# A change to a kernel

A Trainium2 kernel in raw Bass. Each change is traced through the code before it is run; then its result is given, and at the end why.

## The inputs

The reference program's inputs, by name, type and shape:

~~~text
x: float32 [2, 1024, 256]
ctx_768: float32 [2, 64, 192]
L0_attn_Wqkv: float32 [768, 256]
L0_attn_Wout: float32 [256, 256]
L0_attn_Wpos: float32 [16, 4]
L0_attn_coeffs: float32 [4, 101]
L0_xattn_w_q: float32 [256, 1024]
L0_xattn_w_k: float32 [192, 1024]
L0_xattn_w_v: float32 [192, 1024]
L0_xattn_w_out: float32 [1024, 256]
L0_xattn_b_out: float32 [256]
L0_ffn_w_gate_w: float32 [256, 8]
L0_ffn_w_gate_b: float32 [8]
L0_ffn_W1: float32 [8, 256, 64]
L0_ffn_b1: float32 [8, 64]
L0_ffn_W2: float32 [8, 64, 256]
L0_ffn_b2: float32 [8, 256]
~~~

## The kernel

This version passes the check below. Parts that the changes do not touch are left out, as marked.

~~~python
from contextlib import ExitStack
import concourse.bass as bass
from concourse import mybir
F32 = mybir.dt.float32
BF16 = mybir.dt.bfloat16
U32 = mybir.dt.uint32
I32 = mybir.dt.int32
ALU = mybir.AluOpType
ACT = mybir.ActivationFunctionType
AX = mybir.AxisListType
P = 128
B, S, D = 2, 1024, 256
TPB = S // P
NT = B * TPB
TOK = B * S
CC = D // P
H, DH = 16, 16
SCALE = DH ** -0.5
RES, TAPS, NF = 128, 101, 4
LINE = 2 * S
SLAB = S + (TPB - 1) * P
XH, XD = 16, 64
KV, DC = 64, 192
XSCALE = XD ** -0.5
HKV = XH * KV
NK = XH * XD // P
E, SUB = 8, 64
NM = E * SUB // P
TOPK, KSEL = 2, S // 2
LN_EPS, DEN_EPS = 1e-5, 1e-6
SHIFT_ROW = 6 * DH
STACK = SHIFT_ROW + 1
AHEAD = 5
UNITS = 4
STEPS = H // 2
TILES = UNITS * TPB
FACTOR_TILES = 2
ESLAB = S + (FACTOR_TILES - 1) * P
ASLAB = SLAB - FACTOR_TILES * P
LOW_SUM = 2.0 ** -80
HALF = TPB // 2
FPOS = 1
BANKS = 8
XBUF = 5
FIN_AT, TURN_AT = 3, 5
UMARGIN = 1.05
Q_ROWS = {1: [(0, 1, 1), (4, 2, 1)], 2: [(1, 2, 2)], 3: [(2, 1, 1)]}
K_ROWS = {1: [(0, 3, 1)], 2: [(3, 2, 1)], 3: [(5, 1, 1)]}
class Counter:
    def __init__(self, eng, sem):
        self.eng, self.sem, self.n = eng, sem, 0
    def __call__(self, ins):
        self.n += 1
        ins.then_inc(self.sem, 1)
        self.eng.wait_ge(self.sem, self.n)
def decoder_layer(nc, x, ctx_in, w_qkv, w_o, w_pos, coeffs, xw_q, xw_k, xw_v, xw_o, xb_o,
                  gate_w, gate_b, ffn_w1, ffn_b1, ffn_w2, ffn_b2, out):
    with ExitStack() as stack:
        def sb(name, shape, dt=F32):
            return stack.enter_context(nc.sbuf_tensor(name, shape, dt))
        def sem(name):
            return stack.enter_context(nc.semaphore(name))
        ps = stack.enter_context(nc.psum_tensor("ps", [P, BANKS, 512], F32))
        xt = sb("xt", [P, NT, D])
        xn = sb("xn", [P, 2, 4, D])
        lnT = sb("lnT", [P, CC, TOK])
        o_all = sb("o_all", [P, NT, (H + 1) * DH])
        lnTr = o_all[:, :, :].rearrange("p a b -> p (a b)")[:, 0:CC * TOK].rearrange("p (c t) -> p c t", c=CC)
        big = sb("big", [P, NT * H * 32])
        v_all = big[:, :].rearrange("p (t h d) -> p t h d", t=NT, h=H)
# ... lines 71 to 99 left out
        def cut(region, at, shape, dt=F32):
            n = 1
            for s in shape[1:]:
                n *= s
            n = n * (2 if dt == BF16 else 4) // 4
            v = region[0:shape[0], at:at + n]
            if dt != F32:
                v = v.bitcast(dt)
            if len(shape) == 3:
                v = v.rearrange("p (a b) -> p a b", b=shape[2])
            if len(shape) == 4:
                v = v.rearrange("p (a b c) -> p a b c", b=shape[2], c=shape[3])
            return v, at + n
        ring_f = ring[:, :, :].rearrange("p a b -> p (a b)")
        xvw_f = xvw[:, :, :, :].rearrange("p a b c -> p (a b c)")
        onehot, at = cut(ring_f, 0, [P, LINE])
        parts_q, at = cut(ring_f, at, [P, 2, 3, TOK], BF16)
        line_sb, at = cut(ring_f, 0, [P, 512])
        eline_sb, at = cut(ring_f, at, [P, 512])
        bound_sb, _ = cut(ring_f, at, [H, TOK], BF16)
        w_nat, at = cut(xvw_f, 0, [P, 6, D])
        wo_nat, at = cut(xvw_f, at, [P, CC, D])
        wq_nat, at = cut(big, 0, [P, CC, XH * XD])
        wqT, at = cut(big, at, [P, NK, D])
        wk_nat, at = cut(big, at, [P, 2, XH * XD])
        wv_nat, at = cut(big, at, [P, 2, XH * XD])
        xwo, at = cut(side, 0, [P, NK, D])
        kbd, at = cut(side, at, [P, B * NK, P])
        vbd, at = cut(side, at, [P, B * NK, P])
        parts_k, _ = cut(side, 0, [P, 2, 3, TOK], BF16)
        parts = (parts_q, parts_k)
        ctx_nat, at = cut(side, at, [P, DC])
        ctxT, at = cut(side, at, [P, 2, P])
        ramp, at = cut(side, at, [TAPS, RES])
        ceff, at = cut(side, at, [TAPS, H])
        bias_h, at = cut(side, at, [H, RES])
        biasT, at = cut(side, at, [RES, 32])
        coef_sb, at = cut(side, at, [NF, TAPS])
        wposT, at = cut(side, at, [NF, H])
        norm_sel, at = cut(side, at, [P, 2, 32], BF16)
        assert at <= 7936
        v_st_f = v_st[:, :, :, :].rearrange("p a b c -> p (a b c)")
        sq, _ = cut(v_st_f, 0, [P, 4, 512], BF16)
        resid, _ = cut(xn[:, :, :, :].rearrange("p a b c -> p (a b c)"), 0, [P, 4, 512])
        slab = side[:, 0:2 * ASLAB].rearrange("p (a b) -> p a b", a=2)
        st_q = side[:, 2 * ASLAB:2 * ASLAB + 4 * 512].bitcast(BF16).rearrange("p (a b) -> p a b", a=UNITS)
        st_k = side[:, 2 * ASLAB + 4 * 512:2 * ASLAB + 8 * 512].bitcast(BF16).rearrange("p (a b) -> p a b", a=UNITS)
        eslab, _ = cut(lnT[:, :, :].rearrange("p a b -> p (a b)"), 0, [P, 2, ESLAB])
        slab_g = side[:, 0:SLAB]
        xp, at = cut(ring_f, 0, [P, XBUF, HKV])
        xpT, at = cut(ring_f, at, [P, 3, HKV])
        w1, at = cut(side, 0, [P, CC, E * SUB])
        w2, at = cut(side, at, [P, NM, D])
        b2x, at = cut(side, at, [P, B, D])
        pick, at = cut(side, at, [P, B * NM, P], BF16)
        sel_b, at = cut(side, at, [P, S], BF16)
        block8, at = cut(side, at, [P, P], BF16)
        digits, at = cut(side, at, [P, 10], U32)
        gates, at = cut(side, at, [P, 4, NT * E])
        expw, at = cut(side, at, [P, E])
        sel_f, at = cut(side, at, [P, S])
        assert at <= 7936
        gT, at = cut(ring_f, 0, [P, 512])
        rrep, at = cut(ring_f, at, [P, TPB, P])
        rr, at = cut(ring_f, at, [P, S])
        junk, at = cut(ring_f, at, [P, S])
        above, at = cut(ring_f, at, [P, S])
        prefix, at = cut(ring_f, at, [P, S])
        o_out, _ = cut(xn[:, :, :, :].rearrange("p a b c -> p (a b c)"), 0, [P, 4, 2 * D])
        d_q = nc.dram_tensor("d_q", (7, H * DH, TOK), BF16, kind="Internal").ap()
        d_k = nc.dram_tensor("d_k", (7, H * DH, TOK), BF16, kind="Internal").ap()
        d_line = nc.dram_tensor("d_line", (H, LINE), F32, kind="Internal").ap()
        d_max = nc.dram_tensor("d_max", (2, S), BF16, kind="Internal").ap()
        d_eline = nc.dram_tensor("d_eline", (H, LINE), F32, kind="Internal").ap()
        small_in, x_in = sem("small_in"), [sem(f"x_in{g}") for g in range(4)]
        w_in, xw_in, xwo_in, ffn_in = sem("w_in"), sem("xw_in"), sem("xwo_in"), sem("ffn_in")
        const_ready, gw_zeroed, gate_in = sem("const_ready"), sem("gw_zeroed"), sem("gate_in")
        dve_step, act_step, pool_step = sem("dve_step"), sem("act_step"), sem("pool_step")
        job_done, act_took, dve_took = sem("job_done"), sem("act_took"), sem("dve_took")
        ln_done = sem("ln_done")
        part1_done, resid_done, part2_done, sq_done, part3_done = (
            sem("part1_done"), sem("resid_done"), sem("part2_done"), sem("sq_done"), sem("part3_done"))
        parts_out, line_out, bound_out = sem("parts_out"), sem("line_out"), sem("bound_out")
        kmax_done, v_zeroed = sem("kmax_done"), sem("v_zeroed")
        EXP_LINE = 8
        PARTS_OUT = sum(2 * len(runs) for rows in (Q_ROWS, K_ROWS) for runs in rows.values())
        stack_in = [sem(f"stack_in{u}") for u in range(UNITS)]
        slab_in = [sem(f"slab_in{h}") for h in range(2)]
        eslab_in = [sem(f"eslab_in{h}") for h in range(2)]
        qk_done, add_done, exp_done, fexp_done, factor_done, pv_done = (
            sem("qk_done"), sem("add_done"), sem("exp_done"), sem("fexp_done"), sem("factor_done"), sem("pv_done"))
        heads_out, turned, finished, v_staged = sem("heads_out"), sem("turned"), sem("finished"), sem("v_staged")
        attn_step, load_go, stage_go = sem("attn_step"), sem("load_go"), sem("stage_go")
        bo_added, centred, xexp_done, xrecip_done, xprob_done = (
            sem("bo_added"), sem("centred"), sem("xexp_done"), sem("xrecip_done"), sem("xprob_done"))
        rrep_done, digit_asked, chosen, out_done = sem("rrep_done"), sem("digit_asked"), sem("chosen"), sem("out_done")
        worst_done, worst_turned, general_known = sem("worst_done"), sem("worst_turned"), sem("general_known")
        g_rows, g_in, g_v, g_qk, g_add, g_max, g_maxout, g_row, g_exp, g_pv, g_heads, g_turned, g_fin, g_step = (
            sem(f"general_{n}") for n in "rows in v qk add max maxout row exp pv heads turned fin step".split())
        stored = [sem(f"stored{i}") for i in range(4)]
        ffn_const, gcentred, gexp_done = sem("ffn_const"), sem("gcentred"), sem("gexp_done")
        jobs = []
        def turns(name, g):
            return [(name, (g, c), "act") for c in range(CC)]
        jobs += [("wT", n, "act") for n in range(3)] + [("woT", 0, "act")]
        for g in range(4):
            jobs += turns("lnT", g) + [("lnTr", (g, c), "dve") for c in range(CC)]
            jobs += {0: [("ceff", 0, "dve"), ("bias", 0, "dve"), ("biasT", 0, "dve"), ("ctxT", 0, "act")],
                     1: [("line", 0, "dve")] + [("kT", n, "act") for n in range(2)] + [("vT", n, "dve") for n in range(2)],
                     2: [("wqT", n, "act") for n in range(4)] + [("xa", n, "act") for n in range(4)],
                     3: [("xa", n, "act") for n in range(4, 8)] + [("xvw", n, "dve") for n in range(8)]}[g]
        proj_order = [(half, n, e) for half in (1, 0) for n in range(4) for e in range(2)]
        for i, (half, n, e) in enumerate(proj_order):
            jobs.append(("proj", (half, n, e), "dve"))
            if e == 1 and i > 1:
                jobs.append(("norm", i // 2 - 1, "dve" if i // 2 - 1 < 4 else "act"))
        jobs.append(("norm", 7, "act"))
        jobs += [("v", n, "act") for n in range(NT // 2)]
        TURN_LAG, OUT_LAG = 3, 4
# ... lines 219 to 233 left out
        for kind, k in plan:
# ... lines 235 to 259 left out
        def taken(eng, j):
            who = jobs[j][2]
            eng.wait_ge(took[who], sum(k[2] == who for k in jobs[:j + 1]))
        def bank(j):
            return ps[:, j % BANKS, :]
        def job(pe, name, key):
            j = index[name, key]
            if j >= BANKS:
                taken(pe, j - BANKS)
            return bank(j)
        def result(eng, name, key):
            j = index[name, key]
            eng.wait_ge(job_done, j + 1)
            return bank(j)
        def after(eng, name, key):
            eng.wait_ge(job_done, index[name, key] + 1)
        lnr_at = [(g // 2) * S + 512 * (1 - g % 2) for g in range(4)]
        slot_of = [g % 3 for g in range(TILES)]
        pv_pos = [h + k for h in range(0, TILES, HALF) for k in (0, 2, 3, FPOS)]
        rank = {g: i for i, g in enumerate(pv_pos)}
        FACTORS, ADDS = TILES // HALF, TILES - TILES // HALF
        key_tile = [(2, 0, 3, 4, 5, 1, 6, 7)[g % TPB] for g in range(TILES)]
        def is_factor(g):
            return g % HALF == FPOS
        def factors_to(g):
            return (g + HALF - FPOS) // HALF
        def slot_before(g):
            k = g - 1
            while slot_of[k % TILES] != slot_of[g % TILES]:
                k -= 1
            return k
        def read_out(eng, it, g):
            if is_factor(g):
                eng.wait_ge(fexp_done, it * FACTORS + factors_to(g))
            else:
                eng.wait_ge(add_done, it * ADDS + (g + 1 - factors_to(g)))
        def ring_free(eng, it, g):
            eng.wait_ge(pv_done, it * TILES + rank[g] + 1)
        block = stack.enter_context(nc.Block())
        @block.sync
        def _(sp):
            sp.dma_start(w_nat, w_qkv.rearrange("(a p) c -> p a c", p=P)).then_inc(w_in, 16)
            sp.dma_start(wo_nat, w_o.rearrange("(a p) c -> p a c", p=P)).then_inc(w_in, 16)
            for g in range(4):
                sp.dma_start(xt[:, 4 * g:4 * g + 4, :],
                             x.rearrange("b (t p) c -> p (b t) c", p=P)[:, 4 * g:4 * g + 4, :]).then_inc(x_in[g], 16)
            for w_sb, w in ((wk_nat, xw_k), (wv_nat, xw_v)):
                sp.dma_start(w_sb[:, 0, :], w[0:P, :]).then_inc(xw_in, 16)
                sp.dma_start(w_sb[0:DC - P, 1, :], w[P:DC, :]).then_inc(xw_in, 16)
            sp.dma_start(wq_nat, xw_q.rearrange("(a p) n -> p a n", p=P)).then_inc(xw_in, 16)
            sp.dma_start(xwo, xw_o.rearrange("(k p) n -> p k n", p=P)).then_inc(xwo_in, 16)
            taken(sp, index["line", 0])
            for n in range(4):
                sp.dma_start(d_line[:, n * 512:(n + 1) * 512], line_sb[32 * n:32 * n + H, :]).then_inc(line_out, 16)
            sp.wait_ge(act_step, EXP_LINE)
            for n in range(4):
                sp.dma_start(d_eline[:, n * 512:(n + 1) * 512], eline_sb[32 * n:32 * n + H, :]).then_inc(line_out, 16)
            for half, rows, dst in ((1, K_ROWS, d_k), (0, Q_ROWS, d_q)):
                sp.wait_ge(part3_done, 8 * (2 - half))
                for e in range(2):
                    for part, runs in rows.items():
                        for first, n, step in runs:
                            to = dst[first:first + step * (n - 1) + 1:step, e * P:(e + 1) * P, :].rearrange("r q t -> q r t")
                            frm = parts[half][:, e, part - 1, :].unsqueeze(1).broadcast_to([P, n, TOK])
                            sp.dma_start(to, frm).then_inc(parts_out, 16)
            taken(sp, index["norm", 7])
            sp.dma_start(d_q[6].rearrange("(h r) t -> h r t", r=DH)[:, 0, :], bound_sb).then_inc(bound_out, 16)
            sp.wait_ge(line_out, 16 * 8)
            sp.wait_ge(parts_out, 16 * PARTS_OUT)
            sp.wait_ge(bound_out, 16)
            def load_products(head, u, b, done):
                for dst, src in ((st_q, d_q), (st_k, d_k)):
                    v = bass.AP(tensor=src.tensor, offset=head * (DH * TOK) + b * S,
                                ap=[[H * DH * TOK, 6], [TOK, DH], [1, S]])
                    sp.dma_start(dst[0:SHIFT_ROW, u, :], v).then_inc(done, 16)
            def load_stack(head, u):
                load_products(head, u, u % 2, stack_in[u])
                v = bass.AP(tensor=d_q.tensor, offset=6 * H * DH * TOK + head * (DH * TOK) + (u % 2) * S,
                            ap=[[TOK, 1], [1, S]])
                sp.dma_start(st_q[SHIFT_ROW:STACK, u, :], v).then_inc(stack_in[u], 16)
            def load_slab(dst, src, head, at, n, done):
                v = bass.AP(tensor=src.tensor, offset=head * LINE + at, ap=[[1, P], [1, n]])
                sp.dma_start(dst, v).then_inc(done, 16)
            for u in range(UNITS):
                load_stack(u // 2, u)
                if u % 2 == 0:
                    load_slab(slab[:, u // 2, :], d_line, u // 2, FACTOR_TILES * P, ASLAB, slab_in[u // 2])
                    load_slab(eslab[:, u // 2, :], d_eline, u // 2, 0, ESLAB, eslab_in[u // 2])
            with sp.Fori(0, STEPS - 1) as it:
                for u in range(UNITS):
                    sp.wait_ge(qk_done, it * TILES + TPB * (u + 1))
                    load_stack(it * 2 + 2 + u // 2, u)
                    if u % 2 == 1:
                        sp.wait_ge(add_done, it * ADDS + ADDS // UNITS * (u + 1))
# ... lines 354 to 358 left out
            with sp.If(sp.value_load(general[0:1, 0:1], min_val=0, max_val=1) > 0):
                with sp.Fori(0, H) as h:
                    for b in range(B):
                        n = h * B + (b + 1)
                        sp.wait_ge(g_fin, n)
                        load_products(h, 0, b, g_in)
                        load_slab(slab_g, d_line, h, 0, SLAB, g_in)
                        sp.wait_ge(g_max, n)
                        with nc.allow_non_contiguous_dma("a column of maxima to a row"):
                            sp.dma_start(d_max.rearrange("a (t p) -> p a t", p=P), mx_p[:, :, :]).then_inc(g_maxout, 16)
                        sp.wait_ge(g_maxout, n * 16)
                        sp.dma_start(st_q[SHIFT_ROW:SHIFT_ROW + 2, 0, :], d_max).then_inc(g_row, 16)
                sp.wait_ge(g_fin, H * B + 1)
            sp.wait_ge(ffn_const, 1)
# ... lines 373 to 384 left out
        def _(pool):
# ... lines 386 to 388 left out
            step(pool.affine_select(out=ident[:, :], in_=ident[:, :], compare_op=ALU.not_equal, fill=1.0,
                                    base=0, pattern=[[-1, P]], channel_multiplier=1))
            pool.sem_inc(const_ready, 1)
            step(pool.affine_select(out=anti[:, :], in_=anti[:, :], compare_op=ALU.not_equal, fill=1.0,
                                    base=1 - P, pattern=[[1, P]], channel_multiplier=1))
            pool.sem_inc(const_ready, 1)
            step(pool.iota(ramp, pattern=[[1, RES]], base=0, channel_multiplier=-1, allow_small_or_imprecise_dtypes=True))
            step(pool.tensor_scalar(ramp, ramp, 0.0, None, ALU.max))
# ... lines 397 to 399 left out
            for at, base, way in ((0, (RES - 1) * (S - 1), -1), (S, RES - 1, 1)):
                part = onehot[:, at:at + S]
                step(pool.affine_select(out=part, in_=part, compare_op=ALU.is_ge, fill=0.0, base=base + (S - 1) // 2,
                                        pattern=[[way * (RES - 1), S]], channel_multiplier=-(S - 1)))
                step(pool.affine_select(out=part, in_=part, compare_op=ALU.is_ge, fill=0.0, base=(S - 1) // 2 - base,
                                        pattern=[[-way * (RES - 1), S]], channel_multiplier=S - 1))
            pool.sem_inc(const_ready, 1)
            step(pool.memset(kbd, 0.0))
            step(pool.memset(vbd, 0.0))
            pool.sem_inc(const_ready, 1)
            step(pool.memset(norm_sel, 1.0))
            for e in range(2):
                part = norm_sel[:, e, :]
                step(pool.affine_select(out=part, in_=part, compare_op=ALU.is_ge, fill=0.0, base=P * e,
                                        pattern=[[-DH, 32]], channel_multiplier=1))
                step(pool.affine_select(out=part, in_=part, compare_op=ALU.is_ge, fill=0.0, base=DH - 1 - P * e,
                                        pattern=[[DH, 32]], channel_multiplier=-1))
            step(pool.memset(gw_sb[:, :, :], 0.0))
            step(pool.memset(ones[:, :], 1.0))
            pool.sem_inc(const_ready, 1)
            after(pool, "xa", 7)
            after(pool, "vT", 1)
            step(pool.memset(v_all[:, :, :, DH:32], 0.0))
            pool.memset(v_all[:, :, :, DH:DH + 1], 1.0).then_inc(v_zeroed, 1)
            for i, (half, n, e) in enumerate(proj_order):
                taken(pool, index["proj", (half, n, e)])
                pool.wait_ge(part2_done, i + 1)
                p_ = parts[half][:, e, :, n * 512:(n + 1) * 512]
                pool.tensor_tensor(p_[:, 2, :], resid[:, i % 4, :], p_[:, 1, :], ALU.subtract).then_inc(part3_done, 1)
            pool.wait_ge(v_zeroed, 1)
            after(pool, "norm", 7)
            pool.wait_ge(parts_out, 16 * PARTS_OUT)
            step(pool.memset(st_k[SHIFT_ROW:STACK, :, :], -1.0))
            pool.sem_inc(const_ready, 1)
            def stage(head, u):
                b = u % 2
                return pool.tensor_copy(v_st[:, u, :, :], v_all[:, b * TPB:(b + 1) * TPB, :, :].rearrange(
                    "p t h d -> p t (h d)")[:, :, bass.ds(head * 32, 32)])
            taken(pool, index["v", NT // 2 - 1])
            for u in range(UNITS - 1):
                stage(u // 2, u).then_inc(v_staged, 1)
            def attention(it, last=False):
                for k in range(FACTORS):
                    g, u = k * HALF + FPOS, k * HALF // TPB
                    if k % 4 == 0:
                        pool.wait_ge(eslab_in[u // 2], it * 16 + 16)
                    pool.wait_ge(fexp_done, it * FACTORS + (k + 1))
# ... lines 447 to 449 left out
                    if k % 2 == 0 and (u == 0 or not last):
                        pool.wait_ge(pv_done, it * TILES + TPB * (u + 1))
                        pool.sem_inc(stage_go, 1)
                        stage(it * 2 + (1 if u == 0 else 2 + (u - 1) // 2), (u - 1) % UNITS).then_inc(v_staged, 1)
            with pool.Fori(0, STEPS - 1) as it:
                attention(it)
            attention(STEPS - 1, last=True)
            pool.wait_ge(general_known, 1)
            with pool.If(pool.value_load(general[0:1, 0:1], min_val=0, max_val=1) > 0):
                pool.wait_ge(factor_done, STEPS * FACTORS)
                pool.memset(st_k[SHIFT_ROW:SHIFT_ROW + 2, 0, :], -1.0).then_inc(g_rows, 1)
                pool.wait_ge(g_rows, 1)
                with pool.Fori(0, H) as h:
                    for b in range(B):
                        pool.wait_ge(g_fin, h * B + (b + 1))
                        pool.sem_inc(stage_go, 1)
                        pool.tensor_copy(v_st[:, 0, :, :], v_all[:, b * TPB:(b + 1) * TPB, :, :].rearrange(
                            "p t h d -> p t (h d)")[:, :, bass.ds(h * 32, 32)]).then_inc(g_v, 1)
                pool.wait_ge(g_fin, H * B + 1)
            step(pool.memset(b2x, 0.0))
# ... lines 470 to 486 left out
            for kind, k in plan:
                if kind == "norm2":
                    pool.wait_ge(ln_done, ln_order.index((kind, k)) + 1)
                    pool.tensor_tensor(xt[:, 4 * k:4 * k + 4, :], xt[:, 4 * k:4 * k + 4, :],
                                       bo_bc[:, :].unsqueeze(1).broadcast_to([P, 4, D]), ALU.add).then_inc(bo_added, 1)
                elif kind == "logits":
                    pool.wait_ge(xrecip_done, k + 1)
# ... lines 494 to 497 left out
        def _(act):
# ... lines 499 to 502 left out
            act.dma_start(ctx_nat, ctx_in.rearrange("b k c -> (b k) c")).then_inc(small_in, 16)
            act.dma_start(bo_bc[:, :], xb_o.rearrange("(a c) -> a c", a=1).broadcast_to([P, D])).then_inc(small_in, 16)
            act.dma_start(gb_bc[:, :], gate_b.rearrange("(a c) -> a c", a=1).broadcast_to([P, E])).then_inc(small_in, 16)
            def copy(name, key, dst, **kw):
                act.activation(dst, result(act, name, key), ACT.Copy, **kw).then_inc(act_took, 1)
            def turned_group(name, g):
                for c in range(CC):
                    copy(name, (g, c), lnT[:, c, g * 512:(g + 1) * 512])
# ... lines 511 to 518 left out
            turned_group("lnT", 1)
            act.wait_ge(const_ready, 4)
            for n in range(2):
                b_ = result(act, "kT", n)
                for hl in range(2):
                    rows = slice(64 * hl, 64 * hl + 64)
                    for b in range(B):
                        ins = act.activation(kbd[rows, b * NK + 4 * n:b * NK + 4 * n + 4, 64 * hl:64 * hl + 64],
                                             b_[rows, :].rearrange("p (k c) -> p k c", k=4)[:, :, b * KV:(b + 1) * KV],
                                             ACT.Copy)
                        ins.then_inc(act_took if hl and b else act_step, 1)
            turned_group("lnT", 2)
            taken(act, index["line", 0])
# ... lines 532 to 536 left out
            for n in range(8):
                if n == 4:
                    turned_group("lnT", 3)
                copy("xa", n, xa_f[:, n * 512:(n + 1) * 512])
            act.wait_ge(const_ready, 5)
            act.dma_start(gw_sb[:, :, 0:E], gate_w.rearrange("(c p) e -> p c e", p=P)).then_inc(gate_in, 16)
            def second_part(i):
                half, n, e = proj_order[i]
                taken(act, index["proj", (half, n, e)])
                act.activation(parts[half][:, e, 1, n * 512:(n + 1) * 512], resid[:, i % 4, :], ACT.Copy).then_inc(part2_done, 1)
            def bound(n):
                b_ = result(act, "norm", 4 + n)
                if n == 0:
                    act.wait_ge(kmax_done, 1)
                act.activation(bound_sb[:, n * 512:(n + 1) * 512], b_[0:H, :], ACT.Sqrt,
                               scale=head_s[:, 4 + n // 2:5 + n // 2]).then_inc(act_took, 1)
            for i, (half, n, e) in enumerate(proj_order):
                act.activation(parts[half][:, e, 0, n * 512:(n + 1) * 512], result(act, "proj", (half, n, e)), ACT.Copy,
                               scale=SCALE if half == 0 else 1.0).then_inc(part1_done, 1)
                if i:
                    second_part(i - 1)
# ... lines 558 to 566 left out
            def heads(o):
                return act.activation(o_sb[:, o, :], ps[:, 6 + o, 0:D], ACT.Copy).then_inc(heads_out, 1)
            with act.Fori(0, STEPS) as it:
                for k in range(FACTORS):
                    g = k * HALF
                    act.wait_ge(qk_done, it * TILES + g + FPOS + 1)
                    ring_free(act, it, g + FPOS)
                    slot = slot_of[g + FPOS]
                    act.activation(ring[:, (g + FPOS) % TPB, :],
                                   ps[:, 2 * slot:2 * slot + 2, :].rearrange("p a b -> p (a b)"), ACT.Exp).then_inc(fexp_done, 1)
                    for first in (g, g + 2, g + 3):
                        act.wait_ge(add_done, it * ADDS + (first + 1 - factors_to(first)))
                        r_ = ring[:, first % TPB, :]
                        act.activation(r_, r_, ACT.Exp).then_inc(exp_done, 1)
                    if k % 2 == 0:
                        u = g // TPB
                        act.wait_ge(pv_done, it * TILES + TPB * (u + 1))
                        heads((u - 1) % 2)
            act.wait_ge(pv_done, (STEPS * UNITS + 1) * TPB)
# ... lines 586 to 615 left out
        def _(pe):
            def end(ins):
                ins.then_inc(job_done, 1)
            def turn4(name, key, ins_):
                b_ = job(pe, name, key)
                for src, m, at in ins_:
                    last = pe.transpose(b_[0:src.shape[1], at:at + P], src, m[:, :])
                end(last)
            def turn_norm(name, kind, g, m, back=False):
                i_ = ln_order.index((kind, g))
                pe.wait_ge(ln_done, i_ + 1)
                for c in range(CC):
                    turn4(name, (g, c), [(xn[:, i_ % 2, i, c * P:(c + 1) * P], m, (3 - i if back else i) * P)
                                         for i in range(4)])
            def cross_weights(w, name, n):
                b_ = job(pe, name, n)
                for i in range(4):
                    k = 4 * n + i
                    pe.matmul(b_[:, i * P:(i + 1) * P], w[:, 0, k * P:(k + 1) * P], ctxT[:, 0, :],
                              start=True, stop=False, skip_group_check=True)
                    last = pe.matmul(b_[:, i * P:(i + 1) * P], w[0:DC - P, 1, k * P:(k + 1) * P], ctxT[0:DC - P, 1, :],
                                     start=False, stop=True, skip_group_check=True)
                end(last)
            def cross_keys(n):
                c, b, k0 = n // 4, n // 2 % 2, 4 * (n % 2)
                b_ = job(pe, "xa", n)
                for i in range(4):
                    last = pe.matmul(b_[:, i * P:(i + 1) * P], wqT[:, k0 + i, c * P:(c + 1) * P], kbd[:, b * NK + k0 + i, :],
                                     start=True, stop=True, skip_group_check=True)
                end(last)
            pe.wait_ge(const_ready, 1)
            pe.wait_ge(w_in, 32)
            for n in range(3):
                turn4("wT", n, [(w_nat[:, (4 * n + i) % 6, ((4 * n + i) // 6) * P:((4 * n + i) // 6 + 1) * P], ident, i * P)
                                for i in range(4)])
            turn4("woT", 0, [(wo_nat[:, i % 2, (i // 2) * P:(i // 2 + 1) * P], ident, i * P) for i in range(4)])
            pe.wait_ge(const_ready, 2)
            for g in range(4):
                turn_norm("lnT", "norm1", g, ident)
                turn_norm("lnTr", "norm1", g, anti, back=True)
                if g == 0:
                    pe.wait_ge(small_in, 96)
                    pe.wait_ge(const_ready, 3)
                    end(pe.matmul(job(pe, "ceff", 0)[0:TAPS, 0:H], coef_sb, wposT, start=True, stop=True))
                    taken(pe, index["ceff", 0])
# ... lines 661 to 695 left out
            taken(pe, index["lnTr", (3, 1)])
            pe.wait_ge(const_ready, 5)
            def norm(k):
                pe.wait_ge(sq_done, 2 * k + 2)
                b_ = job(pe, "norm", k)
                for e in range(2):
                    last = pe.matmul(b_[0:32, :], norm_sel[:, e, :], sq[:, (2 * k + e) % 4, :],
                                     start=(e == 0), stop=(e == 1))
                end(last)
            for i, (half, n, e) in enumerate(proj_order):
                b_ = job(pe, "proj", (half, n, e))
                src = lnTr if half else lnT
                for c in range(CC):
                    last = pe.matmul(b_, wT[:, c, half * D + e * P:half * D + (e + 1) * P],
                                     src[:, c, n * 512:(n + 1) * 512], start=(c == 0), stop=(c == CC - 1))
                end(last)
                if e == 1 and i > 1:
                    norm(i // 2 - 1)
            norm(7)
            for n in range(NT // 2):
                b_ = job(pe, "v", n)
                for i in range(2):
                    for c in range(CC):
                        last = pe.matmul(b_[:, i * D:(i + 1) * D], lnTr[:, c, (2 * n + i) * P:(2 * n + i + 1) * P],
                                         wT[:, c, 2 * D:3 * D], start=(c == 0), stop=(c == CC - 1), skip_group_check=True)
                end(last)
            def scores(it, g):
                gi = g % TILES
                u, jt = gi // TPB, key_tile[gi]
                if gi % TPB == 0:
                    pe.wait_ge(stack_in[u], it * 48 + 48 * (1 + g // TILES))
                if slot_before(g) >= 0:
                    read_out(pe, it, slot_before(g))
                for q in range(2):
                    last = pe.matmul(ps[:, 2 * slot_of[gi] + q, :], st_k[0:STACK, u, jt * P:(jt + 1) * P],
                                     st_q[0:STACK, u, q * 512:(q + 1) * 512], start=True, stop=True)
                last.then_inc(qk_done, 1)
            def weighted(it, i):
                g = pv_pos[i]
                u, o = i // TPB, i // TPB % 2
                if i % TPB == 0:
                    pe.wait_ge(v_staged, it * UNITS + u + 1)
                    pe.wait_ge(finished, it * UNITS + u + 1)
                if is_factor(g):
                    pe.wait_ge(factor_done, it * FACTORS + g // HALF + 1)
                else:
                    pe.wait_ge(exp_done, it * ADDS + (g + 1 - factors_to(g)))
                for c in range(4):
                    last = pe.matmul(ps[32 * c:32 * c + 32, 6 + o, 0:D], v_st[:, u, key_tile[g], :],
                                     ring[:, g % TPB, c * D:(c + 1) * D],
                                     start=(i % TPB == 0), stop=(i % TPB == TPB - 1), skip_group_check=True)
                last.then_inc(pv_done, 1)
            def turn(wait, o):
                pe.wait_ge(heads_out, wait)
                for t in range(2):
                    last = pe.transpose(ps[:, 6 + o, D + t * P:D + (t + 1) * P], o_sb[:, o, t * P:(t + 1) * P], ident[:, :])
                last.then_inc(turned, 1)
            def attention(it, last=False):
                for i in range(TILES):
                    if i + AHEAD < TILES or not last:
                        scores(it, i + AHEAD)
                    weighted(it, i)
                    if i % TPB == TURN_AT:
                        turn(it * UNITS + (i // TPB + 1), (i // TPB + 1) % 2)
            taken(pe, index["v", NT // 2 - 1])
            pe.wait_ge(const_ready, 6)
            for i in range(2):
                for t in range(2):
                    at = (1 - i) * D + t * P
                    last = pe.matmul(ps[:, 6 + i, at:at + P], ones[:, :], ones[:, :], start=True, stop=True,
                                     skip_group_check=True)
                last.then_inc(*((turned, 1), (pv_done, TPB))[i])
            for g in range(AHEAD):
                scores(0, g)
            with pe.Fori(0, STEPS - 1) as it:
                attention(it)
            attention(STEPS - 1, last=True)
            turn(STEPS * UNITS + 1, 1)
            pe.wait_ge(worst_done, 1)
            pe.transpose(ps[0:1, 0, 0:P], worst[:, 0:1], ident[:, :]).then_inc(worst_turned, 1)
            pe.wait_ge(general_known, 1)
            with pe.If(pe.value_load(general[0:1, 0:1], min_val=0, max_val=1) > 0):
                pe.wait_ge(g_rows, 1)
                with pe.Fori(0, H) as h:
                    for b in range(B):
                        n = h * B + (b + 1)
                        base = h * (B * 2 * TPB) + b * 2 * TPB
                        pe.wait_ge(g_in, n * 48)
                        for qt in range(TPB):
                            if qt >= 2:
                                pe.wait_ge(g_add, base + (qt - 1))
                            for q in range(2):
                                last = pe.matmul(ps[:, 2 * (qt % 2) + q, :], st_q[0:SHIFT_ROW, 0, qt * P:(qt + 1) * P],
                                                 st_k[0:SHIFT_ROW, 0, q * 512:(q + 1) * 512], start=True, stop=True)
                            last.then_inc(g_qk, 1)
                        pe.wait_ge(g_row, n * 16)
                        pe.wait_ge(g_v, n)
                        for jt in range(TPB):
                            pe.wait_ge(g_add, base + (TPB + jt - 1))
                            for q in range(2):
                                last = pe.matmul(ps[:, 2 * (jt % 2) + q, :], st_k[0:SHIFT_ROW + 2, 0, jt * P:(jt + 1) * P],
                                                 st_q[0:SHIFT_ROW + 2, 0, q * 512:(q + 1) * 512], start=True, stop=True)
                            last.then_inc(g_qk, 1)
                            pe.wait_ge(g_exp, h * (B * TPB) + (b * TPB + jt + 1))
# ... lines 800 to 809 left out
            for kind, k in plan:
                if kind == "wo":
                    for c in range(CC):
                        turn4("oT", (k, c), [(o_all[:, 4 * k + i, DH + c * P:DH + (c + 1) * P], ident, i * P) for i in range(4)])
                    taken(pe, index["oT", (k, 1)])
                    for n in range(2 * k, 2 * k + 2):
# ... lines 816 to 853 left out
            def hidden(key):
                m, n = key
                b_ = job(pe, "w1", key)
                for c in range(CC):
                    last = pe.matmul(b_, w1[:, c, m * P:(m + 1) * P], lnT[:, c, n * 512:(n + 1) * 512],
                                     start=(c == 0), stop=(c == CC - 1))
                end(last)
            def second(t):
                b_ = job(pe, "w2", t)
                for m in range(NM):
                    pe.matmul(b_[:, 0:D], hid[:, m, t * P:(t + 1) * P], w2[:, m, :], start=(m == 0), stop=False)
                end(pe.matmul(b_[:, 0:D], sel_f[:, (t % TPB) * P:(t % TPB + 1) * P], b2x[:, t // TPB, :],
                              start=False, stop=True))
# ... lines 867 to 892 left out
        def _(dve):
            step = Counter(dve, dve_step)
            def layer_norm(kind, g):
                i_ = ln_order.index((kind, g))
                for i in range(4):
                    dve.bn_stats(st[:, i, :], xt[:, 4 * g + i, :]).then_inc(dve_step, 1)
                step.n += 4
                dve.wait_ge(dve_step, step.n)
                for i in range(4):
                    dve.bn_aggr(mv[:, i, :], st[:, i, :]).then_inc(dve_step, 1)
                step.n += 4
                dve.wait_ge(dve_step, step.n)
                var, r_, a_, b_ = (ln_s[:, i, :] for i in range(4))
                step(dve.tensor_scalar(var, mv[:, :, 1], LN_EPS, None, ALU.add))
                step(dve.tensor_scalar(a_.bitcast(I32), var.bitcast(I32), 1, None, ALU.logical_shift_right))
                step(dve.tensor_scalar(r_.bitcast(I32), a_.bitcast(I32), -1.0, float(0x5F3759DF), ALU.mult, ALU.add))
                for _ in range(4):
                    step(dve.tensor_tensor(a_, r_, r_, ALU.mult))
                    step(dve.scalar_tensor_tensor(out=b_, in0=a_, scalar=-0.5, in1=var, op0=ALU.mult, op1=ALU.mult))
                    step(dve.scalar_tensor_tensor(out=r_, in0=b_, scalar=1.5, in1=r_, op0=ALU.add, op1=ALU.mult))
                if i_ >= 2:
                    before, g_ = ln_order[i_ - 2]
                    after(dve, "lnTr" if before == "norm1" else before + "T", (g_, 1))
                for i in range(4):
                    ins = dve.tensor_scalar(xn[:, i_ % 2, i, :], xt[:, 4 * g + i, :], mv[:, i, 0:1], r_[:, i:i + 1],
                                            ALU.subtract, ALU.mult)
                    if i == 3:
                        ins.then_inc(ln_done, 1)
                dve.wait_ge(ln_done, i_ + 1)
            def first_norm(g):
                dve.wait_ge(x_in[g], 16)
                layer_norm("norm1", g)
            def take_back(g):
                for c in range(CC):
                    dve.tensor_copy(lnTr[:, c, lnr_at[g]:lnr_at[g] + 512], result(dve, "lnTr", (g, c))).then_inc(dve_took, 1)
# ... lines 928 to 933 left out
            dve.tensor_scalar(bias_h, b_, head_s[:, 6:7], None, ALU.subtract).then_inc(dve_took, 1)
            dve.wait_ge(const_ready, 3)
            dve.tensor_copy(biasT[:, 0:H], result(dve, "biasT", 0)[:, 0:H]).then_inc(dve_took, 1)
            first_norm(2)
            take_back(1)
            dve.tensor_copy(line_sb, result(dve, "line", 0)).then_inc(dve_took, 1)
            dve.wait_ge(const_ready, 4)
            for n in range(2):
                b_ = result(dve, "vT", n)
                for hl in range(2):
                    rows = slice(64 * hl, 64 * hl + 64)
                    ins = dve.tensor_copy(
                        vbd.rearrange("p (b k) c -> p b k c", b=B)[rows, :, 4 * n:4 * n + 4, 64 * hl:64 * hl + 64],
                        b_[rows, :].rearrange("p (k b c) -> p b k c", k=4, b=B))
                ins.then_inc(dve_took, 1)
            first_norm(3)
# ... lines 950 to 954 left out
            for i, (half, n, e) in enumerate(proj_order):
                dve.wait_ge(part1_done, i + 1)
                if i >= 4:
                    dve.wait_ge(part3_done, i - 3)
                p1 = parts[half][:, e, 0, n * 512:(n + 1) * 512]
                dve.scalar_tensor_tensor(out=resid[:, i % 4, :], in0=bank(index["proj", (half, n, e)]),
# ... lines 961 to 972 left out
            def finish(col, n, b):
                heads = ps[:, 6 + b, D:2 * D].rearrange("p (t c d) -> p t c d", t=2, c=4)
                dve.wait_ge(turned, n + 1)
                dve.reciprocal(rs[:, :, :], heads[:, :, :, DH]).then_inc(attn_step, 1)
                dve.wait_ge(attn_step, n * 2 + 1)
                dve.tensor_tensor(low[:, :, :], low[:, :, :], rs[:, :, :], ALU.max).then_inc(attn_step, 1)
                dst = o_all[:, b * TPB:(b + 1) * TPB, :].rearrange("p (c t) k -> p t c k", t=2)[:, :, :, bass.ds(col, DH)]
                dve.tensor_tensor(dst, heads[:, :, :, 0:DH], rs[:, :, :].unsqueeze(3).broadcast_to([P, 2, 4, DH]),
                                  ALU.mult).then_inc(finished, 1)
                dve.wait_ge(attn_step, n * 2 + 2)
            step(dve.memset(low[:, :, :], 0.0))
            with dve.Fori(0, STEPS) as it:
                for g in range(TILES):
# ... lines 986 to 988 left out
                    if g % (2 * TPB) == 0:
                        dve.wait_ge(slab_in[u // 2], it * 16 + 16)
                    dve.wait_ge(qk_done, it * TILES + g + 1)
                    ring_free(dve, it, g)
                    at = (jt - FACTOR_TILES) * P
# ... lines 994 to 1008 left out
            with dve.If(dve.value_load(general[0:1, 0:1], min_val=0, max_val=1) > 0):
                dve.sem_inc(g_fin, 1)
                with dve.Fori(0, H) as h:
                    for b in range(B):
# ... lines 1013 to 1036 left out
                        dve.wait_ge(g_turned, n)
                        dve.reciprocal(rs[:, :, :], heads[:, :, :, DH]).then_inc(g_step, 1)
                        dve.wait_ge(g_step, s0 + (TPB + 3))
                        dst = o_all[:, b * TPB:(b + 1) * TPB, :].rearrange("p (c t) k -> p t c k", t=2)[
# ... lines 1041 to 1045 left out
            def sums(t):
                dve.wait_ge(xexp_done, t + 1)
                step(dve.tensor_reduce(x_s[:, 1, t % 8, :], xp[:, t % XBUF, :].rearrange("p (h k) -> p h k", k=KV),
                                       AX.X, ALU.add))
                dve.reciprocal(x_s[:, 1, t % 8, :], x_s[:, 1, t % 8, :]).then_inc(xrecip_done, 1)
            def finish_tile(t):
                if t >= 4:
                    dve.wait_ge(stored[t % 4], 16 * (t // 4))
                dve.tensor_tensor(o_out[:, t % 4, 0:D], result(dve, "w2", t)[:, 0:D], xt[:, t, :], ALU.add).then_inc(out_done, 1)
                dve.wait_ge(out_done, t + 1)
                dve.sem_inc(dve_took, 1)
            for kind, k in plan:
# ... lines 1058 to 1067 left out
                elif kind == "logits":
                    if k >= XBUF:
                        after(dve, "xpT", (k - XBUF, 1))
                    for hf in range(2):
# ... lines 1072 to 1074 left out
                        dve.tensor_tensor(xp[:, k % XBUF, hf * 512:(hf + 1) * 512].rearrange("p (h k) -> p h k", k=KV), b_,
                                          m.unsqueeze(2).broadcast_to([P, 8, KV]), ALU.subtract).then_inc(centred, 1)
                        dve.wait_ge(centred, 2 * k + hf + 1)
                        dve.sem_inc(dve_took, 1)
# ... lines 1079 to 1091 left out
            def wide(v):
                return v.unsqueeze(2).broadcast_to([P, NT, E])
# ... lines 1094 to 1159 left out
_INS = ["x", "ctx_768", "L0_attn_Wqkv", "L0_attn_Wout", "L0_attn_Wpos", "L0_attn_coeffs", "L0_xattn_w_q",
        "L0_xattn_w_k", "L0_xattn_w_v", "L0_xattn_w_out", "L0_xattn_b_out", "L0_ffn_w_gate_w", "L0_ffn_w_gate_b",
        "L0_ffn_W1", "L0_ffn_b1", "L0_ffn_W2", "L0_ffn_b2"]
_OUTS = [((B, S, D), "float32")]
def kernel(**inputs):
# ... lines 1165 to 1170 left out
    for name in _INS:
        a = _np.ascontiguousarray(inputs[name])
        arrays[f"in_{name}_dram"] = a
        args.append(nc.dram_tensor(f"in_{name}_dram", a.shape, _mybir.dt.from_np(a.dtype), kind="ExternalInput").ap())
    for i, (shape, dtype) in enumerate(_OUTS):
        dt = _mybir.dt.from_np(_np.dtype(dtype))
        args.append(nc.dram_tensor(f"out_{i}_dram", shape, dt, kind="ExternalOutput").ap())
# ... lines 1178 to 1182 left out
~~~

## The check

Each version is built for the chip and then run in the instruction-level simulator with its race detector on. The run must end, and the outputs must be finite and agree with the reference within bounds. A version can fail by a data race, a semaphore race, a deadlock, NaN or inf, wrong values, a read of memory that it has not written, or a refusal by the build. The simulator fills memory that was never written with NaN and refuses most reads of bytes that still belong to an earlier tile. The race detector takes semaphore waits and drains, with what follows from them, as order. Queue order serves between TensorE's matmuls and transposes, except in the row-tile case below; on another engine it does not order a compute instruction's write after an earlier compute instruction's read, whatever the distance. It also counts as data races, when nothing orders them, two engines on one PSUM bank and 32-partition quadrant, reads included; two matmuls from different row tiles of one tiling mode into one bank and quadrant; and two Pool instructions in which different Q7 cores both read or both write the same 16 partitions, the cores being counted from each operand's start partition. A wait on an engine's compute instruction covers its earlier compute instructions. Most reads of SBUF or PSUM bytes last written under another tensor's name are refused, padding included.

## Change 1, to the kernel above

~~~diff
--- before.py
+++ after.py
@@ -44,8 +44,9 @@
 XBUF = 5
 FIN_AT, TURN_AT = 3, 5
 UMARGIN = 1.05
-Q_ROWS = {1: [(0, 1, 1), (4, 2, 1)], 2: [(1, 2, 2)], 3: [(2, 1, 1)]}
-K_ROWS = {1: [(0, 3, 1)], 2: [(3, 2, 1)], 3: [(5, 1, 1)]}
+Q_RUNS = ((0, 1, 3, 0), (3, 1, 2, 0), (5, 0, 1, 0))
+K_RUNS = ((0, 0, 3, 0), (3, 0, 2, 1), (5, 0, 1, 2))
+LOADS = len(Q_RUNS) + len(K_RUNS)
 class Counter:
     def __init__(self, eng, sem):
         self.eng, self.sem, self.n = eng, sem, 0
@@ -166,8 +167,9 @@
         above, at = cut(ring_f, at, [P, S])
         prefix, at = cut(ring_f, at, [P, S])
         o_out, _ = cut(xn[:, :, :, :].rearrange("p a b c -> p (a b c)"), 0, [P, 4, 2 * D])
-        d_q = nc.dram_tensor("d_q", (7, H * DH, TOK), BF16, kind="Internal").ap()
-        d_k = nc.dram_tensor("d_k", (7, H * DH, TOK), BF16, kind="Internal").ap()
+        d_q = nc.dram_tensor("d_q", (3, H * DH, TOK), BF16, kind="Internal").ap()
+        d_k = nc.dram_tensor("d_k", (3, H * DH, TOK), BF16, kind="Internal").ap()
+        d_bound = nc.dram_tensor("d_bound", (H, TOK), BF16, kind="Internal").ap()
         d_line = nc.dram_tensor("d_line", (H, LINE), F32, kind="Internal").ap()
         d_max = nc.dram_tensor("d_max", (2, S), BF16, kind="Internal").ap()
         d_eline = nc.dram_tensor("d_eline", (H, LINE), F32, kind="Internal").ap()
@@ -179,10 +181,9 @@
         ln_done = sem("ln_done")
         part1_done, resid_done, part2_done, sq_done, part3_done = (
             sem("part1_done"), sem("resid_done"), sem("part2_done"), sem("sq_done"), sem("part3_done"))
-        parts_out, line_out, bound_out = sem("parts_out"), sem("line_out"), sem("bound_out")
+        kparts_out, qparts_out, line_out, bound_out = sem("kparts_out"), sem("qparts_out"), sem("line_out"), sem("bound_out")
         kmax_done, v_zeroed = sem("kmax_done"), sem("v_zeroed")
         EXP_LINE = 8
-        PARTS_OUT = sum(2 * len(runs) for rows in (Q_ROWS, K_ROWS) for runs in rows.values())
         stack_in = [sem(f"stack_in{u}") for u in range(UNITS)]
         slab_in = [sem(f"slab_in{h}") for h in range(2)]
         eslab_in = [sem(f"eslab_in{h}") for h in range(2)]
@@ -314,28 +315,25 @@
             sp.wait_ge(act_step, EXP_LINE)
             for n in range(4):
                 sp.dma_start(d_eline[:, n * 512:(n + 1) * 512], eline_sb[32 * n:32 * n + H, :]).then_inc(line_out, 16)
-            for half, rows, dst in ((1, K_ROWS, d_k), (0, Q_ROWS, d_q)):
-                sp.wait_ge(part3_done, 8 * (2 - half))
-                for e in range(2):
-                    for part, runs in rows.items():
-                        for first, n, step in runs:
-                            to = dst[first:first + step * (n - 1) + 1:step, e * P:(e + 1) * P, :].rearrange("r q t -> q r t")
-                            frm = parts[half][:, e, part - 1, :].unsqueeze(1).broadcast_to([P, n, TOK])
-                            sp.dma_start(to, frm).then_inc(parts_out, 16)
+            for i, (half, n, e) in enumerate(proj_order):
+                sp.wait_ge(part3_done, i + 1)
+                sp.dma_start((d_q, d_k)[half][:, e * P:(e + 1) * P, n * 512:(n + 1) * 512].rearrange("r q t -> q r t"),
+                             parts[half][:, e, :, n * 512:(n + 1) * 512]).then_inc(kparts_out if half else qparts_out, 16)
             taken(sp, index["norm", 7])
-            sp.dma_start(d_q[6].rearrange("(h r) t -> h r t", r=DH)[:, 0, :], bound_sb).then_inc(bound_out, 16)
+            sp.dma_start(d_bound, bound_sb).then_inc(bound_out, 16)
             sp.wait_ge(line_out, 16 * 8)
-            sp.wait_ge(parts_out, 16 * PARTS_OUT)
+            sp.wait_ge(kparts_out, 16 * 8)
+            sp.wait_ge(qparts_out, 16 * 8)
             sp.wait_ge(bound_out, 16)
             def load_products(head, u, b, done):
-                for dst, src in ((st_q, d_q), (st_k, d_k)):
-                    v = bass.AP(tensor=src.tensor, offset=head * (DH * TOK) + b * S,
-                                ap=[[H * DH * TOK, 6], [TOK, DH], [1, S]])
-                    sp.dma_start(dst[0:SHIFT_ROW, u, :], v).then_inc(done, 16)
+                for dst, src, runs in ((st_q, d_q, Q_RUNS), (st_k, d_k, K_RUNS)):
+                    for row, step, n, part in runs:
+                        v = bass.AP(tensor=src.tensor, offset=head * (DH * TOK) + (b * S + part * H * DH * TOK),
+                                    ap=[[step * H * DH * TOK, n], [TOK, DH], [1, S]])
+                        sp.dma_start(dst[row * DH:(row + n) * DH, u, :], v).then_inc(done, 16)
             def load_stack(head, u):
                 load_products(head, u, u % 2, stack_in[u])
-                v = bass.AP(tensor=d_q.tensor, offset=6 * H * DH * TOK + head * (DH * TOK) + (u % 2) * S,
-                            ap=[[TOK, 1], [1, S]])
+                v = bass.AP(tensor=d_bound.tensor, offset=head * TOK + (u % 2) * S, ap=[[TOK, 1], [1, S]])
                 sp.dma_start(st_q[SHIFT_ROW:STACK, u, :], v).then_inc(stack_in[u], 16)
             def load_slab(dst, src, head, at, n, done):
                 v = bass.AP(tensor=src.tensor, offset=head * LINE + at, ap=[[1, P], [1, n]])
@@ -428,7 +426,8 @@
                 pool.tensor_tensor(p_[:, 2, :], resid[:, i % 4, :], p_[:, 1, :], ALU.subtract).then_inc(part3_done, 1)
             pool.wait_ge(v_zeroed, 1)
             after(pool, "norm", 7)
-            pool.wait_ge(parts_out, 16 * PARTS_OUT)
+            pool.wait_ge(kparts_out, 16 * 8)
+            pool.wait_ge(part3_done, 16)
             step(pool.memset(st_k[SHIFT_ROW:STACK, :, :], -1.0))
             pool.sem_inc(const_ready, 1)
             def stage(head, u):
@@ -723,7 +722,7 @@
                 gi = g % TILES
                 u, jt = gi // TPB, key_tile[gi]
                 if gi % TPB == 0:
-                    pe.wait_ge(stack_in[u], it * 48 + 48 * (1 + g // TILES))
+                    pe.wait_ge(stack_in[u], it * (16 * (LOADS + 1)) + 16 * (LOADS + 1) * (1 + g // TILES))
                 if slot_before(g) >= 0:
                     read_out(pe, it, slot_before(g))
                 for q in range(2):
@@ -758,13 +757,13 @@
                     if i % TPB == TURN_AT:
                         turn(it * UNITS + (i // TPB + 1), (i // TPB + 1) % 2)
             taken(pe, index["v", NT // 2 - 1])
-            pe.wait_ge(const_ready, 6)
             for i in range(2):
                 for t in range(2):
                     at = (1 - i) * D + t * P
                     last = pe.matmul(ps[:, 6 + i, at:at + P], ones[:, :], ones[:, :], start=True, stop=True,
                                      skip_group_check=True)
                 last.then_inc(*((turned, 1), (pv_done, TPB))[i])
+            pe.wait_ge(const_ready, 6)
             for g in range(AHEAD):
                 scores(0, g)
             with pe.Fori(0, STEPS - 1) as it:
@@ -780,7 +779,7 @@
                     for b in range(B):
                         n = h * B + (b + 1)
                         base = h * (B * 2 * TPB) + b * 2 * TPB
-                        pe.wait_ge(g_in, n * 48)
+                        pe.wait_ge(g_in, n * (16 * (LOADS + 1)))
                         for qt in range(TPB):
                             if qt >= 2:
                                 pe.wait_ge(g_add, base + (qt - 1))
@@ -906,7 +905,7 @@
                 step(dve.tensor_scalar(var, mv[:, :, 1], LN_EPS, None, ALU.add))
                 step(dve.tensor_scalar(a_.bitcast(I32), var.bitcast(I32), 1, None, ALU.logical_shift_right))
                 step(dve.tensor_scalar(r_.bitcast(I32), a_.bitcast(I32), -1.0, float(0x5F3759DF), ALU.mult, ALU.add))
-                for _ in range(4):
+                for _ in range(3):
                     step(dve.tensor_tensor(a_, r_, r_, ALU.mult))
                     step(dve.scalar_tensor_tensor(out=b_, in0=a_, scalar=-0.5, in1=var, op0=ALU.mult, op1=ALU.mult))
                     step(dve.scalar_tensor_tensor(out=r_, in0=b_, scalar=1.5, in1=r_, op0=ALU.add, op1=ALU.mult))
~~~

### Trace

**Step 1. The hunks.**
- Constants: `Q_ROWS`/`K_ROWS` become `Q_RUNS`/`K_RUNS`, tuples read as `row, step, n, part`. `LOADS` = 6.
- DRAM: `d_q` and `d_k` shrink from 7 planes to 3, and `d_bound` (H, TOK) is new.
- Semaphores: `parts_out` splits into `kparts_out` and `qparts_out`, and `PARTS_OUT` goes.
- SP: one store per projection piece (16), the bound stored to `d_bound`, six product loads per stack, and a bound load from `d_bound`.
- Pool: the wait before the `st_k` row memset becomes `kparts_out` 128 plus `part3_done` 16.
- PE: `stack_in` and `g_in` waits go from 48 to 112. `const_ready` 6 moves below the dummy matmuls on banks 6 and 7.
- DVE: Newton passes in `layer_norm` go from 4 to 3.

**Step 2. Do the stacks hold the same products?**
Old Q rows: part 1 fills rows 0, 4, 5; part 2 fills rows 1, 3; part 3 fills row 2. As indices that is q = [0,1,2,1,0,0]. Old K is k = [0,0,0,1,1,2]. The pairs are 00, 10, 20, 11, 01, 02.
New Q: `(0,1,3,0)` gives 0,1,2; `(3,1,2,0)` gives 0,1; `(5,0,1,0)` gives 0. New K: `(0,0,3,0)` gives 0,0,0; `(3,0,2,1)` gives 1,1; `(5,0,1,2)` gives 2. The pairs are 00, 10, 20, 01, 11, 02. Rows 3 and 4 swap places inside one contraction, so the sum has the same six terms.

**Step 3. Addresses of the loads.**
For K run 0, the source is `[[0,3],[TOK,16],[1,S]]`, 48 rows into `st_k[0:48, u, :]`. The next runs fill 48:80 and 80:96, so rows 0..95 are covered once. The destination's partitions come from dim 0 only. The zero step is on the source, and the Trainium skill's DMA page allows a source to repeat; only destinations must name each element once. The largest plane reached is part 2, inside 3 planes. Bound load: head 15, u odd gives 15·2048 + 1024 + 1024 = 32768, exactly the end of `d_bound`.

**Step 4. Are all bytes of `d_q` and `d_k` written before they are read?**
The stores cover e = 0,1 and n = 0..3 for each half: 2·128 rows by 4·512 columns by 3 parts, the whole tensor. `(d_q, d_k)[half]` with half 1 first picks `d_k`, matching `parts = (parts_q, parts_k)`. Source and destination are both [128, 3, 512]. `d_bound` is filled by the one store from `bound_sb`, [16, TOK].
Before the first load SP waits `kparts_out` 128, `qparts_out` 128 and `bound_out` 16. Eight stores share each semaphore, but only the full total is awaited, so no partial count can be mistaken for completion.

**Step 5. Is each store's source complete?**
For i = 0 SP waits `part3_done` 1. Pool gave that after `pool.wait_ge(part2_done, i + 1)`, which covers ACT's write of part index 1 and ACT's earlier write of part index 0 for the same i. Pool's own write is index 2. Middle trip i = 7 is (1,3,1): `part3_done` 8, last K piece. Last trip i = 15 waits 16. Later ACT and Pool writes go to other columns, e or half, so an in-flight store never overlaps them. The source `parts` pieces are never rewritten in this phase.

**Step 6. Does Pool's memset now overrun a live reader?**
`st_k` begins at word 2·1664 + 2048 = 5376 of `side` and ends at 7424. `parts_k` occupies 0..6144, so partition 96 overlaps. `kparts_out` 128 means all eight K stores have finished reading. `parts_q` sits in `ring` at 2048..8192, not in `side`, so Q stores need not be awaited here. `norm_sel` ends near word 7045, under `st_k` too, and its last reader is covered by `after(pool, "norm", 7)`. The earlier tables (`ramp`, `biasT` and others) were formerly covered in part through SP. SP still waits `taken(sp, index["line", 0])` and `EXP_LINE` before its first K store, so the chain through `kparts_out` keeps that. Pool's own last subtracts are covered by `part3_done` 16.

**Step 7. Who protects `parts_q` from attention's writes to `ring`?**
The dummy's `pv_done` 8 already satisfies `ring_free` for the first ranks and may now come earlier. Can ACT or DVE write `ring` while a Q store reads it? Both wait `qk_done` first. `qk_done` 1 needs `scores(0,0)`, which waits `stack_in[0]` 112. Those loads are issued only after SP's `qparts_out` 128. The same chain covers `bound_sb`, in words 1024..2048 of `ring`.

**Step 8. The dummy matmuls ahead of `const_ready` 6.**
They read `ones`, set before `const_ready` 5, which PE waited before the projections. They write banks 6 and 7. The last eight jobs are `v` 0..7, all taken by ACT, and `taken(pe, index["v", NT // 2 - 1])` stays in front, so every bank is released. `turned` 1 arrives sooner, but its user `finish` belongs to DVE's loop. The call is in a left-out part of that loop; the printed part waits `qk_done` ahead of `ring_free`, and `FIN_AT` = 3 names a later trip than g = 0. ACT's `heads(1)` follows `qk_done` and `add_done` waits. `const_ready` 6 still precedes the first `scores`, which is the first reader of row 96 of `st_k`.

**Step 9. Counts.**
A stack has 3 + 3 products and one bound row: 7·16 = 112. `scores` waits it·112 + 112·(1 + g//TILES): it 0, g 0 needs 112; it 0, g 32 needs 224; it 6, g 32 needs 896, the eighth load. The loads number 1 + 7 = 8 per unit, matching. SP issues the next load of unit u only after `qk_done` reaches it·32 + 8(u+1), which is after PE passed its wait for the previous one, so no increments of two loads mix. In the general branch there are six products and `slab_g`: 112 per n, up to 32·112 = 3584. Next loads follow `g_fin`. DVE's own waits there are partly left out; the PE chain through `g_qk` covers the slab in any case.

**Step 10. Is there a cycle?**
Pool reaches its `kparts_out` wait after all sixteen subtracts. SP's stores need only `part3_done`, the line job and ACT's eight steps, none of which depends on Pool's memset. The PE wait moved later than before, which adds no new dependence.

**Step 11. Three Newton passes.**
The seed's relative error is about 0.034, and each pass gives about 1.5e²: 1.8e-3, 4.7e-6, then about 3e-11, below fp32 rounding. The fp32 rounding of the integer seed (about 1e9, spacing 64 to 128) shifts it by parts in 1e5, which the passes absorb. `Counter` counts by itself, so `dve_step` waits stay consistent. What remains is last-bit noise that could in principle touch a top-k choice.

**Step 12. Weighing.**
The riskiest new access is Pool's memset of `st_k` row 96 over old `parts_k` bytes while Q stores may still run. `pool.wait_ge(kparts_out, 16 * 8)` closes it, with `parts_q` lying in `ring`. The early dummy signals are closed by the `stack_in` wait ahead of `qk_done`. No fault was found, so the forecast is that the version passes. The remaining doubt lies in left-out lines and in the last-bit changes.

Verdict before the run: it passes the check (chance of passing: 89 in 100).

### Result

The version passed the check.

## Why change 1 passed

A near version failed with a data race:

~~~text
RaceCondition: Serialization hazard (Pool instruction with Q7 core 6 writing SBUF partitions 96-111 then Pool instruction with Q7 core 0 writing SBUF partitions 96-111): the earlier instruction is Pool instruction #45 and engine Pool is only synchronized with Pool instructions through #41 when the current instruction issues; two Q7 cores both reading, or both writing, the same 16 SBUF partitions at the same time can corrupt data and hang the Pool engine (seen on trn2 hardware). Make the Pool engine wait for the earlier instruction's completion before it issues the current one.
Earlier instruction:
[cut]
~~~

From that version to this one:

~~~diff
--- before.py
+++ after.py
@@ -428,4 +428,5 @@
             after(pool, "norm", 7)
             pool.wait_ge(kparts_out, 16 * 8)
+            pool.wait_ge(part3_done, 16)
             step(pool.memset(st_k[SHIFT_ROW:STACK, :, :], -1.0))
             pool.sem_inc(const_ready, 1)
~~~

The place most easily broken is Pool's own queue at `step(pool.memset(st_k[SHIFT_ROW:STACK, :, :], -1.0))`. Its operand starts at partition 96, so core 0 writes 96-111. The subtracts before it, `pool.tensor_tensor(p_[:, 2, :], ...)`, start at partition 0, so core 6 writes 96-111. They only increment `part3_done`; Pool does not wait after each.

Before the change, `pool.wait_ge(parts_out, 16 * PARTS_OUT)` included the Q stores, which SP issued after `part3_done` 16, so it covered all sixteen subtracts. The new `kparts_out` 128 follows only the eight K pieces. DVE's `dve.wait_ge(part3_done, i - 3)` gives 12 at i = 15, which likely reaches Pool through `norm` 7.

That fits the message: synchronized through #41, hazard with #45, four instructions later. So #45 is likely the sixteenth subtract. `pool.wait_ge(part3_done, 16)` makes Pool wait for it.

The deciding rule comes from the message: two Q7 cores writing the same 16 partitions need a wait on the earlier instruction's completion. The GPSIMD page adds that consecutive Pool instructions are no barrier between cores. The bytes need not overlap: `parts_q` is in `ring`, `st_k` in `side`.

On a chip. No chip run of this version is shown, and a pass in the simulator leaves that open.

The trace in hindsight. The forecast was right. Step 6 decided it: "Pool's own last subtracts are covered by part3_done 16" names the line that separates the two versions. It gives no reason why that line is needed, and the core 6 and core 0 hazard is never mentioned. Step 12 then ranks another risk first, stale `parts_k` bytes against running stores, closed by `kparts_out`; the near version had that wait and still failed. The layout words 5376, 7424, 6144 and 7045 and the counts 112, 896 and 3584 recount correctly. Step 8 rested partly on a left-out `finish` call and on the name `FIN_AT`. The pass settles that doubt, and the last-bit doubt of step 11, for the simulator's check only.

To carry over. When a wait on DMA stores is narrowed to some of them, check which earlier Pool instructions it used to cover. If the next Pool operand starts at another partition, as 96 against 0 here, so that different Q7 cores both read, or both write, the same 16 partitions, Pool needs a wait or an explicit drain that covers the last of them even where the bytes are disjoint.
